# A change to a kernel

A Trainium2 kernel in raw Bass. Each change is traced through the code before it is run; then its result is given, and at the end why.

## The kernel

This version passes the check below. Parts that the changes do not touch are left out, as marked.

~~~python
# ... lines 1 to 5 stand in the diff
ALU = mybir.AluOpType
ACT = mybir.ActivationFunctionType
AX = mybir.AxisListType.X
F32 = mybir.dt.float32
BF16 = mybir.dt.bfloat16
U32 = mybir.dt.uint32
I32 = mybir.dt.int32
P = 128
N, D = 2048, 512
NT = N // P
DC = D // P
NB = 512
# ... lines 18 to 20 left out
HEADS, HID = 8, 64
HP = HEADS // 2
ALPHA = 0.2
BIG = float(2**53)
NW = 1024
# ... lines 26 to 28 left out
CAP = int(1.25 * N * K1 / E1)
SLOTS = E1 * CAP
CT = [min(P, CAP - j) for j in range(0, CAP, P)]
NCT = len(CT)
def layernorm_block(nc, c, tag, transposed, rows=None):
    with ExitStack() as ctx:
# ... lines 35 to 38 left out
        if rows is None:
            rows = ctx.enter_context(nc.sbuf_tensor(f"ln_rows{tag}", [P, NT, D], F32))
        banks = [ctx.enter_context(nc.psum_tensor(f"ln_ps{tag}{i}", [P, DC, P], F32)) for i in range(4)]
# ... lines 42 to 46 left out
        turned = nc.alloc_semaphore(f"ln_turned{tag}")
# ... lines 48 to 86 left out
def load_block(nc, c, x, consts):
    arrived = nc.alloc_semaphore("start_arrived")
    with nc.Block() as block:
        @block.sync
        def _(sp):
            sp.dma_start(c.X[:, :, :], x.rearrange("(t p) d -> p t d", p=P)).then_inc(arrived, 16)
            for sb, dram in consts:
                sp.dma_start(sb[:, :], dram).then_inc(arrived, 16)
            sp.wait_ge(arrived, 16 * (1 + len(consts)))
# ... lines 96 to 99 left out
        sums = ctx.enter_context(nc.sbuf_tensor("deg_sums", [P, 2, NT], F32))
        small = ctx.enter_context(nc.sbuf_tensor("deg_small", [P, 5, NT], F32))
        arrived = [nc.alloc_semaphore(f"deg_arrived{i}") for i in range(2)]
# ... lines 103 to 105 left out
        chain = nc.alloc_semaphore("deg_chain")
# ... lines 107 to 149 left out
def mix_block(nc, c, adj, adj_t, z, y, dinv):
    first = z is not None
    tag = "s" if first else "a"
    src = z if first else y
    with ExitStack() as ctx:
# ... lines 155 to 157 left out
        ps = [ctx.enter_context(nc.psum_tensor(f"mix_{tag}_ps{i}", [P, D], F32)) for i in range(2)]
        arrived = [nc.alloc_semaphore(f"mix_{tag}_arrived{i}") for i in range(2)]
# ... lines 160 to 166 left out
        with nc.Block() as block:
# ... lines 168 to 181 left out
            def _(dve):
# ... lines 183 to 187 left out
                def finish(i, s):
# ... lines 189 to 194 left out
                    else:
                        dve.tensor_tensor(c.X[:, t, :], ps[s][:, :], c.X[:, t, :], ALU.add).then_inc(bank_free, 1)
# ... lines 197 to 205 left out
                else:
                    with dve.Fori(0, NT // 2) as i:
# ... lines 208 to 210 left out
            def _(act):
                if not first:
                    return
                act.sem_inc(half_free, 2)
                with act.Fori(0, NT // 2) as i:
# ... lines 216 to 221 stand in the diff
            def _(pe):
                with pe.Fori(0, NT // 2) as i:
                    for s in range(2):
                        if first:
                            pe.wait_ge(panel_ready, 2 * i + s + 1)
                            pe.wait_ge(half_free, 2 * i + s + 1)
                        else:
                            pe.wait_ge(arrived[s], 16 * i + 16)
                            pe.wait_ge(bank_free, 2 * i + s + 1)
                        for k in range(NT):
                            mm = pe.matmul(ps[s][:, :], pa[s][:, k, :], src[:, k, :],
                                           start=(k == 0), stop=(k == NT - 1))
                        mm.then_inc(product, 1)
def moe0_block(nc, c, xt, router_w, router_b, w1, b1, w2, b2):
    with ExitStack() as ctx:
        def sb(name, shape, dt=F32):
            return ctx.enter_context(nc.sbuf_tensor(f"m0_{name}", shape, dt))
# ... lines 239 to 255 left out
        psh = [ctx.enter_context(nc.psum_tensor(f"m0_h{i}", [P, NB], F32)) for i in range(4)]
        pso = [ctx.enter_context(nc.psum_tensor(f"m0_o{i}", [P, NB], F32)) for i in range(4)]
        s = lambda name: nc.alloc_semaphore(f"m0_{name}")
        small_in, logits, chain, expd = s("small_in"), s("logits"), s("chain"), s("expd")
# ... lines 260 to 263 left out
        TPB = NB // P
        STEPS = 2 * NBS
        with nc.Block() as block:
# ... lines 267 to 278 left out
            def _(pe):
# ... lines 280 to 317 left out
                with pe.Fori(0, E0 // 2) as i:
                    for v in range(STEPS):
# ... lines 320 to 322 left out
                        if v == NBS:
                            pe.wait_ge(o_ready, NT + (STEPS * i + NBS) * TPB)
                            pe.sem_inc(w_free, 1)
                    outs(i, STEPS - 1)
                    pe.wait_ge(o_ready, NT + (STEPS * i + STEPS) * TPB)
                    pe.sem_inc(w_free, 1)
            @block.scalar
            def _(act):
                act.wait_ge(chain, 3)
                act.activation(ex[:, :, :], lg[:, :, :], ACT.Exp).then_inc(expd, 1)
                act.wait_ge(turned, 1)
                for q in range(4):
                    ins = act.activation(RT[:, q * NB:(q + 1) * NB], psh[q][0:E0, :], ACT.Copy)
                ins.then_inc(rt_ready, 1)
                with act.Fori(0, E0 // 2) as i:
                    for v in range(STEPS):
# ... lines 339 to 344 stand in the diff
            @block.vector
            def _(dve):
                dve.sem_inc(o_free, 4)
                n = [0]
                def link(ins):
                    n[0] += 1
                    ins.then_inc(chain, 1)
                    dve.wait_ge(chain, n[0])
# ... lines 353 to 366 left out
                iota = c.iota[:, 0:E0].unsqueeze(1).broadcast_to([P, NT, E0])
# ... lines 368 to 389 left out
def project_block(nc, c, xt, w, a_rows, wh, src, dst):
    with ExitStack() as ctx:
        ws = ctx.enter_context(nc.sbuf_tensor("pr_w", [P, DC, D], F32))
        ar = ctx.enter_context(nc.sbuf_tensor("pr_a", [P, 2, D], F32))
        prod = [ctx.enter_context(nc.sbuf_tensor(f"pr_prod{i}", [P, D], F32)) for i in range(2)]
        ps = [ctx.enter_context(nc.psum_tensor(f"pr_ps{i}", [P, D], F32)) for i in range(4)]
        arrived, done, copied = (nc.alloc_semaphore(f"pr_{n}") for n in ("arrived", "done", "copied"))
        multiplied, reduced = (nc.alloc_semaphore(f"pr_{n}") for n in ("multiplied", "reduced"))
        with nc.Block() as block:
            @block.sync
            def _(sp):
                sp.dma_start(ws[:, :, :], w.rearrange("(k p) f -> p k f", p=P)).then_inc(arrived, 16)
                for j in range(2):
                    sp.dma_start(ar[:, j, :], a_rows[j:j + 1, :].broadcast_to([P, D])).then_inc(arrived, 16)
            @block.tensor
            def _(pe):
                pe.wait_ge(arrived, 48)
                for t in range(NT):
                    if t >= 4:
                        pe.wait_ge(copied, t - 3)
                    for k in range(DC):
                        mm = pe.matmul(ps[t % 4][:, :], xt[:, k, t * P:(t + 1) * P], ws[:, k, :],
                                       start=(k == 0), stop=(k == DC - 1))
                    mm.then_inc(done, 1)
            @block.scalar
# ... lines 415 to 421 stand in the diff
                for t in range(NT):
                    dve.wait_ge(copied, t + 1)
                    for j, to in enumerate((src, dst)):
# ... lines 425 to 431 stand in the diff
                                          ALU.add).then_inc(reduced, 1)
def rows_out(nc, c, ctx, tag, parts):
    sbs = [ctx.enter_context(nc.sbuf_tensor(f"rows{tag}{j}", [f.shape[1], N], dt)) for j, (f, dt, _) in enumerate(parts)]
    banks = [ctx.enter_context(nc.psum_tensor(f"rows{tag}_ps{i}", [32, NB], F32)) for i in range(4)]
    turned, copied, stored = (nc.alloc_semaphore(f"rows{tag}_{n}") for n in ("turned", "copied", "stored"))
    with nc.Block() as block:
        @block.tensor
        def _(pe):
            for j, (f, _, _) in enumerate(parts):
                r = f.shape[1]
                for q in range(N // NB):
                    if j:
                        pe.wait_ge(copied, (j - 1) * (N // NB) + q + 1)
                    for m in range(NB // P):
                        mm = pe.transpose(banks[q][0:r, m * P:(m + 1) * P], f[:, :, q * (NB // P) + m], c.ident[:, :])
                    mm.then_inc(turned, 1)
        @block.vector
        def _(dve):
            for j, (f, _, _) in enumerate(parts):
                r = f.shape[1]
                for q in range(N // NB):
                    dve.wait_ge(turned, j * (N // NB) + q + 1)
                    dve.tensor_copy(sbs[j][:, q * NB:(q + 1) * NB], banks[q][0:r, :]).then_inc(copied, 1)
        @block.sync
        def _(sp):
            for j, (_, _, to) in enumerate(parts):
                sp.wait_ge(copied, (j + 1) * (N // NB))
                sp.dma_start(to, sbs[j][:, :]).then_inc(stored, 16)
            sp.wait_ge(stored, 16 * len(parts))
def neighbour_max_block(nc, c, adj, dst_rows, maxd):
    with ExitStack() as ctx:
# ... lines 463 to 465 left out
        sums = ctx.enter_context(nc.sbuf_tensor("nm_sums", [P, N], F32))
# ... lines 467 to 470 left out
        with nc.Block() as block:
            @block.sync
            def _(sp):
                def load(t, s):
                    sp.dma_start(a[s][:, :], adj[bass.ds(t * P, P), :]).then_inc(a_in[s], 16)
                load(0, 0)
                load(1, 1)
                for h in range(HEADS):
                    sp.dma_start(dst_bc[:, h, :], dst_rows[h:h + 1, :].broadcast_to([P, N])).then_inc(dst_in, 16)
# ... lines 480 to 484 left out
            def _(dve):
                dve.wait_ge(dst_in, 16 * HEADS)
                with dve.Fori(0, NT // 2) as i:
                    for s in range(2):
                        dve.wait_ge(a_in[s], 16 * i + 16)
                        dve.tensor_scalar(masks[s][:, :], a[s][:, :], 0.0, -BIG / ALPHA, ALU.is_le, ALU.mult).then_inc(masked, 1)
                        for h in range(HEADS):
                            dve.wait_ge(dst_in, 16 * HEADS)
                            if h:
# ... lines 494 to 499 stand in the diff
                        dve.wait_ge(maxed, (2 * i + s + 1) * HEADS)
                        dve.tensor_copy(maxd[:, :, bass.ds(2 * i + s, 1)], acc[s][:, :].unsqueeze(2)).then_inc(kept, 1)
def row_terms_block(nc, c, src, dst, maxd, s8, d8, v):
# ... lines 503 to 509 stand in the diff
            def _(dve):
                n = [0]
                def link(ins):
                    n[0] += 1
                    ins.then_inc(chain, 1)
                    dve.wait_ge(chain, n[0])
# ... lines 516 to 529 stand in the diff
        mask = sb("mask", [P, NT, N], BF16)
        work = sb("work", [P, 8, NW])
        arg = [work[:, i, :] for i in range(4)]
        pr = [work[:, 4 + i, :] for i in range(4)]
# ... lines 534 to 685 stand in the diff
        hid = [ctx.enter_context(nc.sbuf_tensor(f"en_h{j}", [P, dims[j + 1] // P, NB], F32)) for j in range(3)]
        psh = [ctx.enter_context(nc.psum_tensor(f"en_ph{i}", [P, NB], F32)) for i in range(2)]
# ... lines 688 to 708 stand in the diff
                        need = max(m - 1, q * len(hidden) + (0 if j == 0 else [h[0] for h in hidden].index(j)))
                        if need:
                            pe.wait_ge(h_done, need)
                        for k in range(dims[j] // P):
                            rhs = encs[:, b * HP + k, at_q] if j == 0 else hid[j - 1][:, k, :]
                            mm = pe.matmul(psh[m % 2][:, :], w[j][:, k, o * P:(o + 1) * P], rhs,
                                           start=(k == 0), stop=(k == dims[j] // P - 1))
                        mm.then_inc(h_ready, 1)
                    pe.wait_ge(h_done, (q + 1) * len(hidden))
                    for t in range(TPB):
                        pe.wait_ge(o_free, q * TPB + t + 1)
                        for k in range(M3 // P):
                            mm = pe.matmul(pso[t][:, :], hid[2][:, k, t * P:(t + 1) * P], w[3][:, k, :],
                                           start=(k == 0), stop=(k == M3 // P - 1))
# ... lines 723 to 728 stand in the diff
                        m = q * len(hidden) + x
                        act.wait_ge(h_ready, m + 1)
                        act.activation(hid[j][:, o, :], psh[m % 2][:, :], ACT.Relu, bias=bias[j][:, o:o + 1]).then_inc(h_done, 1)
# ... lines 732 to 737 stand in the diff
                for t in range(NT):
                    dve.wait_ge(biased, t + 1)
                    dve.wait_ge(o_ready, t + 1)
                    dve.tensor_tensor(c.X[:, t, :], pso[t % 4][:, :], c.X[:, t, :], ALU.add).then_inc(o_free, 1)
def attention_stage(nc, c, dram):
    with ExitStack() as st:
        def sb(name, shape):
# ... lines 745 to 757 stand in the diff
                project_block(nc, c, xt, dram["w_heads"], dram["a_rows"], wh, src, dst)
            with ExitStack() as pre:
                rows_out(nc, c, pre, "d", [(dst, F32, dst_rows)])
# ... lines 761 to 769 stand in the diff
            return ctx.enter_context(nc.sbuf_tensor(f"r_{name}", shape, dt))
        wg = sb("wg", [P, DC, E1])
        before, ones, first_slot = sb("before", [P, P]), sb("ones", [P, P]), sb("first_slot", [P, E1])
        tokens = sb("tokens", [P, NT])
        zero = sb("zero", [1, D])
        sc, hot, mask, places = sb("sc", [P, NT, E1]), sb("hot", [P, K1, NT, E1]), sb("mask", [P, NT, E1]), sb("places", [P, NT, E1])
# ... lines 776 to 783 left out
        psl = ctx.enter_context(nc.psum_tensor("r_psl", [P, NT, E1], F32))
        pst = ctx.enter_context(nc.psum_tensor("r_pst", [P, NT, E1], F32))
        ps1 = [ctx.enter_context(nc.psum_tensor(f"r_ps1_{i}", [P, NB], F32)) for i in range(2)]
        ps3 = [ctx.enter_context(nc.psum_tensor(f"r_ps3_{i}", [P, NB], F32)) for i in range(2)]
        pso = [ctx.enter_context(nc.psum_tensor(f"r_pso{i}", [P, NB], F32)) for i in range(2)]
        s = lambda name: nc.alloc_semaphore(f"r_{name}")
        small_in, sw_in, stored, filled, scattered = s("small_in"), s("sw_in"), s("stored"), s("filled"), s("scattered")
        logits, expd, chain, counted, zeroed = s("logits"), s("expd"), s("chain"), s("counted"), s("zeroed")
        h_ready, gated, h_done, o_ready, o_free = s("h_ready"), s("gated"), s("h_done"), s("o_ready"), s("o_free")
        TPB = NB // P
# ... lines 794 to 865 left out
                def link(ins):
                    n[0] += 1
                    ins.then_inc(chain, 1)
                    dve.wait_ge(chain, n[0])
# ... lines 870 to 939 left out
def experts_block(nc, c, dram, xp, oe, slot_tokens):
    with ExitStack() as ctx:
        def sb(name, shape, dt=F32):
            return ctx.enter_context(nc.sbuf_tensor(f"e_{name}", shape, dt))
# ... lines 944 to 953 left out
        ps1 = [ctx.enter_context(nc.psum_tensor(f"e_ps1_{i}", [P, NB], F32)) for i in range(2)]
        ps3 = [ctx.enter_context(nc.psum_tensor(f"e_ps3_{i}", [P, NB], F32)) for i in range(2)]
        pso = [ctx.enter_context(nc.psum_tensor(f"e_pso{i}", [P, D], F32)) for i in range(2)]
# ... lines 957 to 961 left out
        turned, copied = s("turned"), s("copied")
        h_ready, gated, h_done, o_ready, o_done = s("h_ready"), s("gated"), s("h_done"), s("o_ready"), s("o_done")
        HALF = E1 // 2
        with nc.Block() as block:
            @block.sync
            def _(sp):
# ... lines 968 to 972 left out
                def store(i, u):
                    sp.wait_ge(o_done, 2 + (2 * i + u + 1) * NCT)
                    at = (2 * i + u) * CAP
                    whole = CAP // P
                    sp.dma_start(oe[bass.ds(at, whole * P), :].rearrange("(j p) d -> p j d", p=P), res[u][:, 0:whole, :]).then_inc(res_out[u], 16)
                    sp.dma_start(oe[bass.ds(at + whole * P, CAP - whole * P), :], res[u][0:CT[-1], whole, :]).then_inc(res_out[u], 16)
                    sp.wait_ge(res_out[u], 32 * i + 32)
                    sp.sem_inc(res_free, 1)
                sp.sem_inc(res_free, 2)
                load(0, 0)
                load(0, 1)
                with sp.Fori(0, HALF - 1) as i:
                    for u in range(2):
                        sp.wait_ge(o_ready, (2 * i + u + 1) * NCT)
                        load(i + 1, u)
                        store(i, u)
                for u in range(2):
                    store(HALF - 1, u)
            @block.gpsimd
            def _(pool):
                pool.wait_ge(idx_ready, NCT)
                def gather(i, u):
                    e = 2 * i + u
                    for j, r in enumerate(CT):
                        pool.tensor_copy(idn[u][0:r, j:j + 1], idx[0:r, j, bass.ds(e, 1)]).then_inc(idn_ready, 1)
# ... lines 998 to 1003 stand in the diff
                gather(0, 1)
                with pool.Fori(0, HALF - 1) as i:
                    for u in range(2):
                        pool.wait_ge(turned, (2 * i + u + 1) * NCT)
                        gather(i + 1, u)
            @block.tensor
            def _(pe):
                pe.wait_ge(tok_in, 16)
                for j, r in enumerate(CT):
                    mm = pe.transpose(ps1[0][0:r, j * P:j * P + E1], tok[:, j * P:j * P + r], c.ident[0:E1, 0:E1])
                mm.then_inc(tok_turned, 1)
                with pe.Fori(0, HALF) as i:
                    for u in range(2):
                        for j, r in enumerate(CT):
                            pe.wait_ge(tok_in, 16)
# ... lines 1019 to 1024 stand in the diff
                    for u in range(2):
                        pe.wait_ge(w_in[u], 48 * i + 48)
                        pe.wait_ge(copied, 2 + (2 * i + u + 1) * NCT)
                        for f in range(DC):
                            pe.wait_ge(h_done, (2 * i + u) * DC + f + 1)
                            for j, ps in enumerate((ps1, ps3)):
                                for k in range(DC):
                                    mm = pe.matmul(ps[f % 2][:, 0:CAP], w[u][j][:, k, f * P:(f + 1) * P], xet[u][:, k, :],
                                                   start=(k == 0), stop=(k == DC - 1))
                            mm.then_inc(h_ready, 1)
                    for u in range(2):
                        pe.wait_ge(h_done, 2 + (2 * i + u + 1) * DC)
                        for j, r in enumerate(CT):
                            pe.wait_ge(o_done, (2 * i + u) * NCT + j + 1)
                            for f in range(DC):
                                mm = pe.matmul(pso[(u * NCT + j) % 2][0:r, :], hid[u][:, f, j * P:j * P + r], w[u][2][:, f, :],
                                               start=(f == 0), stop=(f == DC - 1))
                            mm.then_inc(o_ready, 1)
# ... lines 1043 to 1072 left out
def combine_block(nc, c, oe, dest, weight, out):
    RING = 8
    with ExitStack() as ctx:
        got = [ctx.enter_context(nc.sbuf_tensor(f"c_got{i}", [P, D], F32)) for i in range(RING)]
        got_in = [nc.alloc_semaphore(f"c_got_in{i}") for i in range(RING)]
        added, stored = nc.alloc_semaphore("c_added"), nc.alloc_semaphore("c_stored")
# ... lines 1079 to 1102 left out
def moe1_stage(nc, c, dram, out):
# ... lines 1104 to 1106 left out
    with ExitStack() as st:
        dest = st.enter_context(nc.sbuf_tensor("m1_dest", [P, K1, NT], U32))
        weight = st.enter_context(nc.sbuf_tensor("m1_weight", [P, K1, NT], F32))
        with ExitStack() as pre:
            rows = pre.enter_context(nc.sbuf_tensor("m1_rows", [P, NT, D], F32))
            xt = pre.enter_context(nc.sbuf_tensor("m1_xt", [P, DC, N], F32))
            layernorm_block(nc, c, "3", xt, rows)
            route_block(nc, c, rows, xt, dram, xp, oe, slot_tokens, dest, weight)
        experts_block(nc, c, dram, xp, oe, slot_tokens)
# ... lines 1116 to 1118 left out
def build(nc, upto, dram, out, start=0):
    c = Shared()
    with ExitStack() as ctx:
        def sb(name, shape, dt=F32):
            return ctx.enter_context(nc.sbuf_tensor(name, shape, dt))
# ... lines 1124 to 1140 stand in the diff
                layernorm_block(nc, c, "1", xt)
                moe0_block(nc, c, xt, dram["L0_ffn_router_w"], dram["L0_ffn_router_b"], dram["w1_0"],
                           dram["b1_0"], dram["w2_0"], dram["L0_ffn_b2"])
        if start < 3 and upto >= 3:
            attention_stage(nc, c, dram)
        if upto >= 4:
            moe1_stage(nc, c, dram, out)
        if upto < 4:
            stored = nc.alloc_semaphore("stored")
            with nc.Block() as block:
                @block.sync
                def _(sp):
                    sp.dma_start(out.rearrange("(t p) d -> p t d", p=P), c.X[:, :, :]).then_inc(stored, 16)
                    sp.wait_ge(stored, 16)
def layouts(np, inp):
    a = {k: np.ascontiguousarray(inp[k]) for k in ("x", "adj", "L0_ffn_router_w", "L0_ffn_router_b", "L0_ffn_b2")}
    a["adj_t"] = np.ascontiguousarray(inp["adj"].T)
    a["w1_0"] = np.ascontiguousarray(inp["L0_ffn_W1"]).reshape(E0 * D, F0)
    a["w2_0"] = np.ascontiguousarray(inp["L0_ffn_W2"]).reshape(E0 * F0, D)
# ... lines 1160 to 1166 stand in the diff
        a[f"enc_w{j}"] = np.ascontiguousarray(inp[f"L1_gnn_W{j + 1}"].T)
        b = inp[f"L1_gnn_b{j + 1}"]
        a[f"enc_b{j}"] = np.ascontiguousarray(b.reshape(-1, P).T) if j < 3 else np.ascontiguousarray(b)
    a["wg_t"] = np.ascontiguousarray(inp["L1_ffn_wg"].T)
    for j in (1, 2, 3):
        a[f"w{j}_1"] = np.ascontiguousarray(inp[f"L1_ffn_w{j}"]).reshape(E1 * D, D)
        a[f"sw{j}"] = np.ascontiguousarray(inp[f"L1_ffn_sw{j}"])
    a["c_before"] = np.triu(np.ones((P, P), np.float32), 1)
    a["c_ones"] = np.ones((P, P), np.float32)
# ... lines 1176 to 1179 left out
def kernel(**inputs):
# ... lines 1181 to 1186 left out
    dram = {k[3:]: nc.dram_tensor(k, v.shape, _mybir.dt.from_np(v.dtype), kind="ExternalInput").ap() for k, v in arrays.items()}
# ... lines 1188 to 1190 left out
~~~

## The check

Each version is built for the chip and then run in the instruction-level simulator with its race detector on. The run must end, and the outputs must be finite and agree with the reference within bounds. A version can fail by a data race, a semaphore race, a deadlock, NaN or inf, wrong values, a read of memory that it has not written, or a refusal by the build. The simulator fills memory that was never written with NaN and refuses most reads of bytes that still belong to an earlier tile.

## Change 1, to the kernel above

~~~diff
--- before.py
+++ after.py
@@ -1,5 +1,4 @@
 from contextlib import ExitStack
-import ml_dtypes
 import numpy as np
 import concourse.bass as bass
 from concourse import mybir
@@ -216,6 +215,7 @@
                     for s in range(2):
                         act.wait_ge(arrived[s], 32)
                         act.wait_ge(halved, 2 * i + s + 1)
+                        act.sem_inc(c.passed, 1)
                         act.activation(y[:, 2 * i + s, :], half[s][:, :], ACT.Copy,
                                        scale=dinv[:, bass.ds(2 * i + s, 1)]).then_inc(half_free, 1)
             @block.tensor
@@ -339,6 +339,7 @@
                         for h in range(HC0):
                             act.wait_ge(small_in, 64)
                             act.wait_ge(h_ready, (STEPS * i + v) * HC0 + h + 1)
+                            act.sem_inc(c.passed, 1)
                             bias = b1s[:, bass.ds((2 * i + v // NBS) * HC0 + h, 1)]
                             act.activation(ht[v % 2][:, h, :], psh[(v % 2) * HC0 + h][:, :], ACT.Gelu,
                                            bias=bias).then_inc(h_done, 1)
@@ -415,7 +416,8 @@
             def _(act):
                 for t in range(NT):
                     act.wait_ge(done, t + 1)
-                    act.activation(wh[:, t, :], ps[t % 4][:, :], ACT.Copy).then_inc(copied, 1)
+                    act.activation(wh[:, t, 0:D], ps[t % 4][:, :], ACT.Copy)
+                    act.activation(wh[:, t, D:D + HID], ps[t % 4][:, 0:HID], ACT.Copy).then_inc(copied, 1)
             @block.vector
             def _(dve):
                 dve.wait_ge(arrived, 48)
@@ -425,7 +427,7 @@
                         m = 2 * t + j
                         if m >= 2:
                             dve.wait_ge(reduced, m - 1)
-                        dve.tensor_tensor(prod[j][:, :], wh[:, t, :], ar[:, j, :], ALU.mult).then_inc(multiplied, 1)
+                        dve.tensor_tensor(prod[j][:, :], wh[:, t, 0:D], ar[:, j, :], ALU.mult).then_inc(multiplied, 1)
                     for j, to in enumerate((src, dst)):
                         dve.wait_ge(multiplied, 2 * t + j + 1)
                         dve.tensor_reduce(to[:, :, t], prod[j][:, :].rearrange("p (h d) -> p h d", d=HID), AX,
@@ -494,6 +496,7 @@
                                 dve.wait_ge(maxed, (2 * i + s) * HEADS + h)
                             else:
                                 dve.wait_ge(masked, 2 * i + s + 1)
+                            dve.sem_inc(c.passed, 1)
                             dve.tensor_tensor_reduce(out=sums[:, :], in0=dst_bc[:, h, :], in1=masks[s][:, :], scale=1.0,
                                                      scalar=-3.0e38, op0=ALU.add, op1=ALU.max,
                                                      accum_out=acc[s][:, h:h + 1]).then_inc(maxed, 1)
@@ -503,7 +506,6 @@
     with ExitStack() as ctx:
         s = ctx.enter_context(nc.sbuf_tensor("rt_s", [P, HEADS, NT], F32))
         m = ctx.enter_context(nc.sbuf_tensor("rt_m", [P, HEADS, NT], F32))
-        part = ctx.enter_context(nc.sbuf_tensor("rt_part", [P, HEADS, NT], BF16))
         chain = nc.alloc_semaphore("rt_chain")
         with nc.Block() as block:
             @block.vector
@@ -516,14 +518,13 @@
                 al = lambda t: t[:, :, :]
                 link(dve.tensor_tensor(al(s), al(src), al(maxd), ALU.add))
                 link(dve.scalar_tensor_tensor(out=al(m), in0=al(s), scalar=ALPHA, in1=al(s), op0=ALU.mult, op1=ALU.max))
-                link(dve.scalar_tensor_tensor(out=al(s), in0=al(src), scalar=ALPHA, in1=al(m), op0=ALU.mult, op1=ALU.subtract))
+                link(dve.scalar_tensor_tensor(out=al(v), in0=al(src), scalar=ALPHA, in1=al(m), op0=ALU.mult, op1=ALU.subtract))
                 link(dve.tensor_scalar(al(s8), al(src), 1.0 - ALPHA, None, ALU.mult))
                 link(dve.tensor_scalar(al(d8), al(dst), ALPHA - 1.0, None, ALU.mult))
-                for j in range(3):
-                    link(dve.tensor_copy(al(part), al(s)))
-                    link(dve.tensor_copy(v[:, j * HEADS:(j + 1) * HEADS, :], al(part)))
-                    link(dve.tensor_tensor(al(s), al(s), al(part), ALU.subtract))
-def attention_block(nc, c, adj_t, wh, dst, d8, s8_rows, v_rows, enc):
+def attention_block(nc, c, adj_t, wh, dst, d8, s8_rows, v_rows, sums, weights):
+    MASK_STEPS = 4
+    POOLED = MASK_STEPS - 1
+    TAIL_AT, NEXT_AT = 6, 8
     with ExitStack() as ctx:
         def sb(name, shape, dt=F32):
             return ctx.enter_context(nc.sbuf_tensor(f"at_{name}", shape, dt))
@@ -534,152 +535,141 @@
         at = [work[:, 2 * i:2 * i + 2, :].rearrange("p a n -> p (a n)") for i in range(2)]
         whc = [sb(f"whc{i}", [P, NT, P]) for i in range(2)]
         s8 = [sb(f"s8_{i}", [P, NW]) for i in range(2)]
-        vr = [sb(f"vr{i}", [3, NW], BF16) for i in range(2)]
-        ones3 = sb("ones3", [3, P], BF16)
-        rec = sb("rec", [P, NW])
-        hn = sb("hn", [P, NW])
-        low = rec
-        enc_tile = sb("enc_tile", [P, NW])
-        psa = [ctx.enter_context(nc.psum_tensor(f"at_psa{i}", [P, NW], F32)) for i in range(2)]
+        vb = [sb(f"v{i}", [P, NW]) for i in range(2)]
+        stage = [sb(f"stage{i}", [P, NW]) for i in range(2)]
         pso = [ctx.enter_context(nc.psum_tensor(f"at_pso{i}", [P, NW], F32)) for i in range(2)]
         s = lambda name: nc.alloc_semaphore(f"at_{name}")
         at_in = [s("at_in0"), s("at_in1")]
         rows_in = [s("rows_in0"), s("rows_in1")]
-        mask_ready, ones_ready, whc_ready, ones3_ready = s("mask_ready"), s("ones_ready"), s("whc_ready"), s("ones3_ready")
-        sum_ready, arg_ready, pr_ready, pr_used, head_done = s("sum_ready"), s("arg_ready"), s("pr_ready"), s("pr_used"), s("head_done")
-        pso_free, chain, elu_in, elu_out = s("pso_free"), s("chain"), s("elu_in"), s("elu_out")
-        enc_ready, enc_stored, enc_free = s("enc_ready"), s("enc_stored"), s("enc_free")
+        mask_ready, ones_ready, whc_ready = s("mask_ready"), s("ones_ready"), s("whc_ready")
+        arg_ready, pooled, self_masked, pr_ready, pr_used = s("arg_ready"), s("pooled"), s("self_masked"), s("pr_ready"), s("pr_used")
+        pso_free, staged, stage_free, stored = s("pso_free"), s("staged"), s("stage_free"), s("stored")
         NBW = N // NW
         W2 = NW // NB
         PAIR = 2 * NT
-        order = [(b, 2 * i + u) for b in range(NBW) for i in range(HP) for u in range(2)]
+        order = [(b, h) for b in range(NBW) for h in range(HEADS)]
+        flat = lambda a: a[:, :, :].rearrange("p h t -> p (h t)")
         with nc.Block() as block:
             @block.sync
             def _(sp):
+                sp.sem_inc(stage_free, 3)
                 for t in range(NT):
                     if t >= 2:
                         sp.wait_ge(mask_ready, t - 1)
                     sp.dma_start(at[t % 2], adj_t[t * P:(t + 1) * P, :]).then_inc(at_in[t % 2], 16)
+                def store(n):
+                    b, h = order[n]
+                    mine, other = (n % 2) * HID, (1 - n % 2) * HID
+                    sp.wait_ge(staged, n + 2)
+                    sp.dma_start(sums[n * HID:(n + 1) * HID, :], stage[n % 2][mine:mine + HID, :]).then_inc(stored, 16)
+                    sp.dma_start(weights[n:n + 1, :], stage[n % 2][other:other + 1, :]).then_inc(stored, 16)
+                    sp.wait_ge(stored, 32 * (n + 1))
+                    sp.sem_inc(stage_free, 1)
                 for n, (b, h) in enumerate(order):
                     if n >= 2:
-                        sp.wait_ge(arg_ready, 2 + NT * (n - 1))
+                        sp.wait_ge(arg_ready, NT * (n - 1))
                     cols = slice(b * NW, (b + 1) * NW)
                     sp.dma_start(s8[n % 2][:, :], s8_rows[h:h + 1, cols].broadcast_to([P, NW])).then_inc(rows_in[n % 2], 16)
-                    sp.dma_start(vr[n % 2][:, :], v_rows.rearrange("(j h) n -> j h n", h=HEADS)[:, h, cols]).then_inc(rows_in[n % 2], 16)
+                    sp.dma_start(vb[n % 2][:, :], v_rows[h:h + 1, cols].broadcast_to([P, NW])).then_inc(rows_in[n % 2], 16)
+                    if n >= 2:
+                        store(n - 2)
+                for n in range(len(order) - 2, len(order)):
+                    store(n)
             @block.gpsimd
             def _(pool):
-                pool.sem_inc(enc_free, 1)
                 pool.memset(whc[0][:, :, HID:P], 1.0).then_inc(ones_ready, 1)
                 pool.memset(whc[1][:, :, 0:HID], 1.0).then_inc(ones_ready, 1)
-                def store(pair):
-                    pool.wait_ge(enc_ready, pair + 1)
-                    pool.dma_start(enc[pair * P:(pair + 1) * P, :], enc_tile[:, :]).then_inc(enc_stored, 16)
-                    pool.wait_ge(enc_stored, 16 * (pair + 1))
-                    pool.sem_inc(enc_free, 1)
-                for n, (b, h) in enumerate(order):
-                    if n >= 2:
-                        pool.wait_ge(head_done, n - 1)
-                    u = n % 2
-                    pool.tensor_copy(whc[u][:, :, u * HID:(u + 1) * HID], wh[:, :, h * HID:(h + 1) * HID]).then_inc(whc_ready, 1)
-                    if n >= 3 and u:
-                        store(n // 2 - 1)
-                store(len(order) // 2 - 1)
+                pool.wait_ge(mask_ready, NT)
+                with pool.Fori(0, NBW) as b:
+                    with pool.Fori(0, HP) as i:
+                        for k in range(PAIR):
+                            if k % MASK_STEPS == POOLED:
+                                continue
+                            pool.wait_ge(arg_ready, PAIR * (HP * b + i) + k + 1)
+                            pool.tensor_tensor(arg[k % 4], arg[k % 4], mask[:, k % NT, bass.ds(b * NW, NW)], ALU.add).then_inc(pooled, 1)
             @block.tensor
             def _(pe):
                 pe.wait_ge(ones_ready, 2)
-                pe.wait_ge(ones3_ready, 1)
-                pe.wait_ge(mask_ready, NT)
-                def sums(b, i, k):
-                    u, t = k // NT, k % NT
-                    if t == 0:
-                        pe.wait_ge(rows_in[u], 32 * (HP * b + i) + 32)
-                    pe.wait_ge(arg_ready, PAIR * (HP * b + i) + k + 1)
-                    for q in range(W2):
-                        at_q = slice(q * NB, (q + 1) * NB)
-                        pe.matmul(psa[k % 2][:, at_q], c.ident_bf[:, :], mask[:, t, bass.ds(b * NW + q * NB, NB)], start=True, stop=False)
-                        mm = pe.matmul(psa[k % 2][:, at_q], ones3[:, :], vr[u][:, at_q], start=False, stop=True)
-                    mm.then_inc(sum_ready, 1)
-                def weigh(b, i, k):
-                    u, t = k // NT, k % NT
-                    g = PAIR * (HP * b + i) + k
-                    if t == 0:
-                        pe.wait_ge(whc_ready, 2 * (HP * b + i) + u + 1)
-                        pe.wait_ge(pso_free, 2 * (HP * b + i) + u + 1)
-                    pe.wait_ge(pr_ready, g + 5)
-                    for q in range(W2):
-                        at_q = slice(q * NB, (q + 1) * NB)
-                        mm = pe.matmul(pso[u][:, at_q], whc[u][:, t, :], pr[k % 4][:, at_q],
-                                       start=(t == 0), stop=(t == NT - 1))
-                    mm.then_inc(pr_used, 1)
-                    if t == NT - 1:
-                        pe.wait_ge(pr_used, g + 5)
-                        pe.sem_inc(head_done, 1)
                 with pe.Fori(0, NBW) as b:
                     with pe.Fori(0, HP) as i:
-                        sums(b, i, 0)
-                        sums(b, i, 1)
                         for k in range(PAIR):
-                            weigh(b, i, k)
-                            if k + 2 < PAIR:
-                                sums(b, i, k + 2)
+                            u, t = k // NT, k % NT
+                            if t == 0:
+                                pe.wait_ge(whc_ready, 2 * (HP * b + i) + u + 1)
+                                pe.wait_ge(pso_free, 2 * (HP * b + i) + u + 1)
+                            pe.wait_ge(pr_ready, PAIR * (HP * b + i) + k + 5)
+                            for q in range(W2):
+                                at_q = slice(q * NB, (q + 1) * NB)
+                                mm = pe.matmul(pso[u][:, at_q], whc[u][:, t, :], pr[k % 4][:, at_q],
+                                               start=(t == 0), stop=(t == NT - 1))
+                            mm.then_inc(pr_used, 1)
             @block.scalar
             def _(act):
                 act.sem_inc(pr_ready, 4)
+                def take(u, head):
+                    act.activation(whc[u][:, :, u * HID:(u + 1) * HID], wh[:, :, bass.ds(head * HID, HID)],
+                                   ACT.Copy).then_inc(whc_ready, 1)
+                def tail(u, count):
+                    act.wait_ge(pr_used, NT * count + 4)
+                    act.wait_ge(stage_free, count + 1)
+                    act.activation(stage[u][:, :], pso[u][:, :], ACT.Copy).then_inc(pso_free, 1)
+                act.activation(whc[0][:, :, 0:HID], wh[:, :, 0:HID], ACT.Copy).then_inc(whc_ready, 1)
+                act.wait_ge(mask_ready, NT + 1)
                 with act.Fori(0, NBW) as b:
                     with act.Fori(0, HP) as i:
                         for k in range(PAIR):
-                            g = PAIR * (HP * b + i) + k
-                            act.wait_ge(mask_ready, NT)
-                            act.wait_ge(arg_ready, g + 3)
-                            act.wait_ge(pr_used, g + 1)
+                            u, t = k // NT, k % NT
+                            pair = HP * b + i
+                            if k % MASK_STEPS == POOLED:
+                                act.wait_ge(self_masked, (PAIR // MASK_STEPS) * pair + k // MASK_STEPS + 1)
+                            else:
+                                act.wait_ge(pooled, (PAIR - PAIR // MASK_STEPS) * pair + k - k // MASK_STEPS + 1)
+                            act.wait_ge(pr_used, PAIR * pair + k + 1)
+                            act.sem_inc(c.passed, 1)
                             act.activation(pr[k % 4], arg[k % 4], ACT.Exp,
-                                           bias=dst[:, :, :].rearrange("p h t -> p (h t)")[:, bass.ds((2 * i + k // NT) * NT + k % NT, 1)]
-                                           ).then_inc(pr_ready, 1)
-                        act.wait_ge(elu_in, HP * b + i + 1)
-                        act.activation(low[:, :], low[:, :], ACT.Exp).then_inc(elu_out, 1)
+                                           bias=flat(dst)[:, bass.ds((2 * i + u) * NT + t, 1)]).then_inc(pr_ready, 1)
+                            if t == TAIL_AT:
+                                tail(1 - u, 2 * pair + u)
+                                act.wait_ge(pso_free, 2 * pair + u + 2)
+                                act.sem_inc(staged, 1)
+                            if t == NEXT_AT:
+                                act.wait_ge(pso_free, 2 * pair + u + 2)
+                                act.sem_inc(c.passed, 1)
+                                take(1 - u, 2 * i + u + 1)
+                tail(1, HEADS * NBW)
+                act.wait_ge(pso_free, HEADS * NBW + 2)
+                act.sem_inc(staged, 1)
             @block.vector
             def _(dve):
-                dve.sem_inc(arg_ready, 2)
-                dve.sem_inc(pso_free, 2)
                 dve.sem_inc(pr_used, 4)
-                dve.memset(ones3[:, :], 1.0).then_inc(ones3_ready, 1)
+                dve.sem_inc(pso_free, 1)
                 for t in range(NT):
                     dve.wait_ge(at_in[t % 2], 16 * (t // 2 + 1))
                     dve.tensor_scalar(mask[:, t, :], at[t % 2], 0.0, -BIG, ALU.is_le, ALU.mult).then_inc(mask_ready, 1)
-                def normalise(b, i, u):
-                    n = 2 * (HP * b + i) + u
-                    mine, other = slice(u * HID, (u + 1) * HID), slice((1 - u) * HID, (2 - u) * HID)
-                    dve.wait_ge(head_done, n + 1)
-                    dve.reciprocal(rec[mine, :], pso[u][other, :]).then_inc(chain, 1)
-                    dve.wait_ge(chain, 3 * (HP * b + i) + u + 1)
-                    dve.tensor_tensor(hn[mine, :], pso[u][mine, :], rec[mine, :], ALU.mult).then_inc(pso_free, 1)
-                    dve.wait_ge(pso_free, n + 3)
+                dve.memset(pso[1][:, :], 0.0).then_inc(mask_ready, 1)
+                dve.wait_ge(mask_ready, NT + 1)
                 with dve.Fori(0, NBW) as b:
                     with dve.Fori(0, HP) as i:
                         for k in range(PAIR):
                             g = PAIR * (HP * b + i) + k
-                            dve.wait_ge(sum_ready, g + 1)
+                            u = k // NT
                             dve.wait_ge(pr_ready, g + 1)
                             if k % NT == 0:
-                                dve.wait_ge(rows_in[k // NT], 32 * (HP * b + i) + 32)
+                                dve.wait_ge(rows_in[u], 32 * (HP * b + i) + 32)
                             dve.scalar_tensor_tensor(
-                                out=arg[k % 4], in0=s8[k // NT][:, :],
-                                scalar=d8[:, :, :].rearrange("p h t -> p (h t)")[:, bass.ds((2 * i + k // NT) * NT + k % NT, 1)],
-                                in1=psa[k % 2][:, :], op0=ALU.max, op1=ALU.add).then_inc(arg_ready, 1)
-                            if k == NT + 4:
-                                normalise(b, i, 0)
-                        normalise(b, i, 1)
-                        dve.tensor_scalar(low[:, :], hn[:, :], 0.0, None, ALU.min).then_inc(elu_in, 1)
-                        dve.wait_ge(elu_in, HP * b + i + 1)
-                        dve.tensor_scalar(hn[:, :], hn[:, :], 0.0, -1.0, ALU.max, ALU.add).then_inc(chain, 1)
-                        dve.wait_ge(chain, 3 * (HP * b + i) + 3)
-                        dve.wait_ge(elu_out, HP * b + i + 1)
-                        dve.wait_ge(enc_free, HP * b + i + 1)
-                        dve.tensor_tensor(enc_tile[:, :], hn[:, :], low[:, :], ALU.add).then_inc(enc_ready, 1)
-def encoder_block(nc, c, enc, ws, bs):
+                                out=arg[k % 4], in0=s8[u][:, :], scalar=flat(d8)[:, bass.ds((2 * i + u) * NT + k % NT, 1)],
+                                in1=vb[u][:, :], op0=ALU.max, op1=ALU.add).then_inc(arg_ready, 1)
+                            if k % MASK_STEPS == POOLED:
+                                dve.wait_ge(arg_ready, g + 1)
+                                dve.tensor_tensor(arg[k % 4], arg[k % 4], mask[:, k % NT, bass.ds(b * NW, NW)], ALU.add).then_inc(self_masked, 1)
+def encoder_block(nc, c, sums, weights, reciprocals, ws, bs):
+    TILES = N // NW * HP
     dims = (D, M1, M2, M3)
     with ExitStack() as ctx:
-        encs = ctx.enter_context(nc.sbuf_tensor("en_enc", [P, N // NW * HP, NW], F32))
+        encs = ctx.enter_context(nc.sbuf_tensor("en_enc", [P, TILES, NW], F32))
+        rec = ctx.enter_context(nc.sbuf_tensor("en_rec", [P, TILES, NW], F32))
+        low = [ctx.enter_context(nc.sbuf_tensor(f"en_low{i}", [P, NW], F32)) for i in range(2)]
+        den = ctx.enter_context(nc.sbuf_tensor("en_den", [P, N // NW * HEADS * NW // P], F32))
         w = [ctx.enter_context(nc.sbuf_tensor(f"en_w{j}", [P, dims[j] // P, dims[j + 1] if j < 3 else D], F32)) for j in range(4)]
         bias = [ctx.enter_context(nc.sbuf_tensor(f"en_b{j}", [P, dims[j + 1] // P], F32)) for j in range(3)]
         b4 = ctx.enter_context(nc.sbuf_tensor("en_b4", [P, D], F32))
@@ -688,21 +678,34 @@
         pso = [ctx.enter_context(nc.psum_tensor(f"en_po{i}", [P, NB], F32)) for i in range(4)]
         s = lambda name: nc.alloc_semaphore(f"en_{name}")
         arrived, h_ready, h_done, o_ready, o_free, biased = (s(n) for n in ("arrived", "h_ready", "h_done", "o_ready", "o_free", "biased"))
+        den_in, inverted, rec_out, mean, halves, exped = (s(n) for n in ("den_in", "inverted", "rec_out", "mean", "halves", "exped"))
+        rec_in = [s("rec_in0"), s("rec_in1")]
+        enc_ready = s("enc_ready")
         hidden = [(j, o) for j in range(3) for o in range(dims[j + 1] // P)]
         TPB = NB // P
         with nc.Block() as block:
             @block.sync
             def _(sp):
+                sp.dma_start(den[:, :], weights.rearrange("r (a n) -> (r a) n", n=den.shape[1])).then_inc(den_in, 16)
+                sp.dma_start(encs[:, :, :], sums.rearrange("(a p) n -> p a n", p=P)).then_inc(arrived, 16)
+                sp.wait_ge(inverted, 1)
+                sp.dma_start(reciprocals.rearrange("r (a n) -> (r a) n", n=den.shape[1]), den[:, :]).then_inc(rec_out, 16)
+                sp.wait_ge(rec_out, 16)
+                for j in range(TILES):
+                    for u in range(2):
+                        r = 2 * j + u
+                        sp.dma_start(rec[u * HID:(u + 1) * HID, j, :], reciprocals[r:r + 1, :].broadcast_to([HID, NW])).then_inc(rec_in[j % 2], 16)
                 for j in range(4):
                     sp.dma_start(w[j][:, :, :], ws[j].rearrange("(k p) o -> p k o", p=P)).then_inc(arrived, 16)
                 for j in range(3):
                     sp.dma_start(bias[j][:, :], bs[j]).then_inc(arrived, 16)
-                sp.dma_start(encs[:, :, :], enc.rearrange("(a p) n -> p a n", p=P)).then_inc(arrived, 16)
                 sp.dma_start(b4[:, :], bs[3].rearrange("(a n) -> a n", a=1).broadcast_to([P, D])).then_inc(arrived, 16)
             @block.tensor
             def _(pe):
                 pe.wait_ge(arrived, 144)
                 for q in range(N // NB):
+                    if q % (NW // NB) == 0:
+                        pe.wait_ge(enc_ready, (q // (NW // NB) + 1) * HP)
                     b, at_q = q // (NW // NB), slice((q % (NW // NB)) * NB, (q % (NW // NB) + 1) * NB)
                     for x, (j, o) in enumerate(hidden):
                         m = q * len(hidden) + x
@@ -723,6 +726,9 @@
                         mm.then_inc(o_ready, 1)
             @block.scalar
             def _(act):
+                for j in range(TILES):
+                    act.wait_ge(halves, j + 1)
+                    act.activation(low[j % 2][:, :], low[j % 2][:, :], ACT.Exp).then_inc(exped, 1)
                 act.wait_ge(arrived, 144)
                 for q in range(N // NB):
                     for x, (j, o) in enumerate(hidden):
@@ -732,6 +738,23 @@
             @block.vector
             def _(dve):
                 dve.sem_inc(o_free, 4)
+                dve.wait_ge(den_in, 16)
+                dve.reciprocal(den[:, :], den[:, :]).then_inc(inverted, 1)
+                dve.wait_ge(arrived, 16)
+                def elu_end(j):
+                    dve.wait_ge(exped, j + 1)
+                    dve.scalar_tensor_tensor(out=encs[:, j, :], in0=low[j % 2][:, :], scalar=-1.0, in1=encs[:, j, :],
+                                             op0=ALU.add, op1=ALU.max).then_inc(enc_ready, 1)
+                for j in range(TILES):
+                    dve.wait_ge(rec_in[j % 2], 32 * (j // 2 + 1))
+                    dve.tensor_tensor(encs[:, j, :], encs[:, j, :], rec[:, j, :], ALU.mult).then_inc(mean, 1)
+                    if j:
+                        elu_end(j - 1)
+                    dve.wait_ge(mean, j + 1)
+                    if j >= 2:
+                        dve.wait_ge(enc_ready, j - 1)
+                    dve.tensor_scalar(low[j % 2][:, :], encs[:, j, :], 0.0, None, ALU.min).then_inc(halves, 1)
+                elu_end(TILES - 1)
                 dve.wait_ge(arrived, 144)
                 for t in range(NT):
                     dve.tensor_tensor(c.X[:, t, :], c.X[:, t, :], b4[:, :], ALU.add).then_inc(biased, 1)
@@ -745,13 +768,14 @@
             return st.enter_context(nc.sbuf_tensor(f"ga_{name}", shape, F32))
         dst_rows = nc.dram_tensor("ga_dst_rows", [HEADS, N], F32).ap()
         s8_rows = nc.dram_tensor("ga_s8_rows", [HEADS, N], F32).ap()
-        enc = nc.dram_tensor("ga_enc", [N // NW * HP * P, NW], F32).ap()
-        v_rows = nc.dram_tensor("ga_v_rows", [3 * HEADS, N], BF16).ap()
+        v_rows = nc.dram_tensor("ga_v_rows", [HEADS, N], F32).ap()
+        sums = nc.dram_tensor("ga_sums", [N // NW * D, NW], F32).ap()
+        weights, reciprocals = (nc.dram_tensor(f"ga_{n}", [N // NW * HEADS, NW], F32).ap() for n in ("weights", "reciprocals"))
         src, dst, maxd = (sb(n, [P, HEADS, NT]) for n in ("src", "dst", "maxd"))
         s8, d8 = (sb(n, [P, HEADS, NT]) for n in ("s8", "d8"))
-        v = sb("v", [P, 3 * HEADS, NT])
+        v = sb("v", [P, HEADS, NT])
         with ExitStack() as whs:
-            wh = whs.enter_context(nc.sbuf_tensor("ga_wh", [P, NT, D], F32))
+            wh = whs.enter_context(nc.sbuf_tensor("ga_wh", [P, NT, D + HID], F32))
             with ExitStack() as pre:
                 xt = pre.enter_context(nc.sbuf_tensor("ga_xt", [P, DC, N], F32))
                 layernorm_block(nc, c, "2", xt)
@@ -761,9 +785,9 @@
             neighbour_max_block(nc, c, dram["adj"], dst_rows, maxd)
             row_terms_block(nc, c, src, dst, maxd, s8, d8, v)
             with ExitStack() as pre:
-                rows_out(nc, c, pre, "s", [(s8, F32, s8_rows), (v, BF16, v_rows)])
-            attention_block(nc, c, dram["adj_t"], wh, dst, d8, s8_rows, v_rows, enc)
-        encoder_block(nc, c, enc, [dram[f"enc_w{j}"] for j in range(4)], [dram[f"enc_b{j}"] for j in range(4)])
+                rows_out(nc, c, pre, "s", [(s8, F32, s8_rows), (v, F32, v_rows)])
+            attention_block(nc, c, dram["adj_t"], wh, dst, d8, s8_rows, v_rows, sums, weights)
+        encoder_block(nc, c, sums, weights, reciprocals, [dram[f"enc_w{j}"] for j in range(4)], [dram[f"enc_b{j}"] for j in range(4)])
 def route_block(nc, c, rows, xt, dram, xp, oe, slot_tokens, dest, weight):
     with ExitStack() as ctx:
         def sb(name, shape, dt=F32):
@@ -998,6 +1022,7 @@
                     for j, r in enumerate(CT):
                         pool.wait_ge(idx_ready, NCT)
                         pool.wait_ge(idn_ready, e * NCT + j + 1)
+                        pool.sem_inc(c.passed, 1)
                         pool.indirect_dma_start(out=xe[u][0:r, j, :], out_offset=None, in_=xp,
                                                 in_offset=bass.IndirectOffsetOnAxis(ap=idn[u][0:r, j:j + 1], axis=0)).then_inc(x_in[u], 16)
                 gather(0, 0)
@@ -1019,6 +1044,7 @@
                             if j == 0:
                                 pe.wait_ge(x_in[u], 16 * NCT * i + 16 * NCT)
                             pe.wait_ge(copied, (2 * i + u) * NCT + j + 1)
+                            pe.sem_inc(c.passed, 1)
                             for k in range(DC):
                                 mm = pe.transpose(pst[(u * NCT + j) % 2][:, k, 0:r], xe[u][0:r, j, k * P:(k + 1) * P], c.ident[0:r, 0:r])
                             mm.then_inc(turned, 1)
@@ -1124,17 +1150,17 @@
         c.X = sb("X", [P, NT, D])
         c.ident = sb("ident", [P, P])
         c.iota = sb("iota", [P, E1])
-        c.ident_bf = sb("ident_bf", [P, P], BF16)
-        load_block(nc, c, dram["x"], [(c.ident, dram["c_ident"]), (c.ident_bf, dram["c_ident_bf"]), (c.iota, dram["c_iota"])])
+        c.passed = nc.alloc_semaphore("passed")
+        load_block(nc, c, dram["x"], [(c.ident, dram["c_ident"]), (c.iota, dram["c_iota"])])
         if start < 1:
-          with ExitStack() as st:
-            xn = st.enter_context(nc.sbuf_tensor("g0_xn", [P, NT, D], F32))
-            y = st.enter_context(nc.sbuf_tensor("g0_y", [P, NT, D], F32))
-            dinv = st.enter_context(nc.sbuf_tensor("g0_dinv", [P, NT], F32))
-            layernorm_block(nc, c, "0", None, xn)
-            degree_block(nc, c, dram["adj"], dram["adj_t"], xn, dinv)
-            mix_block(nc, c, dram["adj"], dram["adj_t"], xn, y, dinv)
-            mix_block(nc, c, dram["adj"], dram["adj_t"], None, y, dinv)
+            with ExitStack() as st:
+                xn = st.enter_context(nc.sbuf_tensor("g0_xn", [P, NT, D], F32))
+                y = st.enter_context(nc.sbuf_tensor("g0_y", [P, NT, D], F32))
+                dinv = st.enter_context(nc.sbuf_tensor("g0_dinv", [P, NT], F32))
+                layernorm_block(nc, c, "0", None, xn)
+                degree_block(nc, c, dram["adj"], dram["adj_t"], xn, dinv)
+                mix_block(nc, c, dram["adj"], dram["adj_t"], xn, y, dinv)
+                mix_block(nc, c, dram["adj"], dram["adj_t"], None, y, dinv)
         if start < 2 and upto >= 2:
             with ExitStack() as st:
                 xt = st.enter_context(nc.sbuf_tensor("m0_xt", [P, DC, N], F32))
@@ -1160,7 +1186,6 @@
     a["b1_0"] = np.ascontiguousarray(inp["L0_ffn_b1"].reshape(E0 * HC0, P).T)
     a["c_ident"] = np.eye(P, dtype=np.float32)
     a["c_iota"] = np.tile(np.arange(E1, dtype=np.float32), (P, 1))
-    a["c_ident_bf"] = np.eye(P, dtype=ml_dtypes.bfloat16)
     a["w_heads"] = np.ascontiguousarray(inp["L1_gnn_W"].transpose(1, 0, 2)).reshape(D, HEADS * HID)
     a["a_rows"] = np.stack([inp["L1_gnn_a1"].reshape(-1), inp["L1_gnn_a2"].reshape(-1)])
     for j in range(4):
~~~

### Trace

1. The hunks in order.
 - The ml_dtypes import goes.
 - `act.sem_inc(c.passed, 1)` and its kin are added in mix, moe0, neighbour_max, attention and experts.
 - project writes `wh` as 576 columns.
 - row_terms writes `v` directly in F32.
 - attention drops the PSUM `psa` sums. The pool or DVE now adds the mask in SBUF, ACT copies `whc` and evacuates `pso` into `stage`, and SP stores to `sums` and `weights`.
 - encoder gains `rec`, `low`, `den` and the semaphores `den_in`, `inverted`, `rec_out`, `mean`, `halves`, `exped`, `rec_in[2]`, `enc_ready`.
 - stage tensors and `v_rows` are resized, and `c.ident_bf` goes.

2. `c.passed` is allocated in build before any block. No printed line waits on it, so its mixed increments can satisfy nothing.

3. Project: the first copy into `wh[:, t, 0:D]` has no increment; the second carries `copied`. ScalarE is strict FIFO, and both read the same bank before PE reuses it at `copied >= t - 3`. DVE reads only 0:D. Columns 512:576 duplicate head 0.

4. row_terms: `v` = ALPHA*src - m goes through `link`, so each result is awaited. `rows_out` transposes 8 rows of `v` into F32; the destination `[HEADS, N]` F32 matches. No name `part` or `ident_bf` survives in printed code.

5. SBUF during attention, bytes per partition: X 32768, ident 512, six small tensors 3072, wh 16*576*4 = 36864, mask 65536, work 32768, whc 16384, s8 8192, vb 8192, stage 8192. That is 212480, plus iota. The limit is about 224 - 16 = 208 KiB = 212992. It fits by a few hundred bytes, which is tight. PSUM: two `pso` of 4 KiB are 4 banks.

6. Attention arguments: does the mask addition race with reuse? DVE at g writes `arg[g%4]` after `pr_ready >= g+1`; at g = 4 that means exp 0 finished. Pool waits `arg_ready >= 32*pair+k+1`. ACT waits `24*pair + k - k//4 + 1`: k = 0 gives 1, k = 2 gives 3, k = 4 gives 4, k = 30 gives 24. Step k = 3 is DVE's, with `self_masked >= 1`, and k = 31 needs 8. The counts agree, and DVE waits for its own `arg_ready` before the in-place add. All operands are in SBUF, so pool can reach them.

7. PE and pr slots: exp g waits `pr_used >= g+1`, with 4 seeded, so matmul step g-4 is complete. PE waits g+5 on `pr_ready`. The seeds come before any engine increment that depends on them.

8. `pso`: `pso_free` starts at 1. Head 0 needs 1. At t = 6 of head 0, `tail(1, 0)` waits `pr_used >= 4`, copies the memset `pso[1]`, and brings it to 2. Head 1 needs 2. Head 2 needs 3, from `tail(0, 1)`. The last `tail(1, 16)` reaches 18, matching the wait. The memset is covered by ACT's `mask_ready >= 17`. No bank is shared between the copy and PE.

9. `whc`: head n+1's copy at t = 8 follows `tail`, which had `pr_used >= 16n+4`, so head n-1 has stopped reading that slot. `take(0, 8)` reads columns 512:576, the duplicate from step 3, so batch two starts with head 0. Initial ACT writes and pool memsets are disjoint in columns.

10. Stage: `tail` count 3 rewrites `stage[0]` needing `stage_free >= 4`, that is, store 0 done. Store n waits `staged >= n+2`. The final tail needs 17 = 3 + 14 stores, and store 13 runs after load 15. Load n waits `arg_ready >= 16(n-1)`, store n-2 waits for a tail within head n-1, whose rows were already loaded. No cycle. The row halves (0 and 64) match ones and data.

11. Encoder arithmetic: max(exp(min(x,0)) - 1, x) is ELU. `low[j%2]` is rewritten only after `enc_ready >= j-1`. `weights` as 128 rows of 128 columns equals `den`. The values look right if the inputs have landed. M1 to M3 are not printed, so no space total there can be formed.

12. Does `dve.wait_ge(arrived, 16)` prove that `encs` landed? SP issues the `encs` DMA with `arrived` and never awaits it. It waits only `inverted >= 1` and `rec_out >= 16`, then issues the reciprocals and the weight DMAs `w[j]`, which also increment `arrived`. Nothing makes those issues follow DVE's wait. DVE increments `inverted` before reaching that wait. Could `w[0]`'s per-engine increments and part of `encs`'s add to 16 while `encs` (32 KiB per partition) is still arriving? The Trainium skill's page "DMA: Bandwidth & Descriptors" says that two in-flight DMAs sharing a semaphore can fill the count early, and that completion is not FIFO per issuing engine. The wait can be met by different increments unless SP's `rec_out >= 16` already shows that `encs` has landed.

13. The same question for `rec_in`: j = 0, 2, 4, 6 all increment `rec_in[0]`, two DMAs each, issued with no wait in between. DVE at j = 0 waits 32 of a final 128. The DMA of j = 2 can contribute before j = 0's second half is complete. DVE then reads `rec[:, 0, :]`. No line orders j = 2's DMA after DVE's wait. Only the last value, 128, would be conclusive.

14. Comparison inside this code: `at_in[t%2]` is guarded by `mask_ready >= t-1`, `rows_in` by `arg_ready`, and PE's `arrived >= 144` is a full total. Those waits are sound, whereas those of step 13 have partial thresholds with later increments unguarded.

15. Weighing: attention traces clean, with tight space (step 5) as a lesser risk. The encoder's `rec_in` thresholds are ambiguous on the printed lines, which is a semaphore race; the associated data read of `rec` is its consequence. The simulator's own timing might deliver the right values, but its race detector is expected to object to the wait. The forecast is a semaphore race, with some chance that DMAs on one queue are treated as ordered and the version passes.

Verdict before the run: it fails with a semaphore race (chance of passing: 35 in 100).

### Result

The version failed with a semaphore race.

~~~text
SemaphoreRace: DVE (I-4716) waits for semaphore $203 en_rec_in0 >= 32, which can be met by SP (I-4503) (incremented it to 16), SP (I-4504) (incremented it to 32) and also by SP (I-4507) (incremented it to 48), SP (I-4508) (incremented it to 64): on hardware the wait may pass after either.
~~~

## Trying a fix

Step 13 found it: DVE I-4716 waits for tile 0's 32 on `rec_in[0]`, supplied by SP I-4503 and I-4504, while tile 2's I-4507 and I-4508 follow unguarded. Holding SP on `mean` orders them, and delays step 12's weight loads past `arrived >= 16` too, without new semaphores.

~~~diff
--- before.py
+++ after.py
@@ -693,4 +693,6 @@
                 sp.wait_ge(rec_out, 16)
                 for j in range(TILES):
+                    if j >= 2:
+                        sp.wait_ge(mean, j - 1)
                     for u in range(2):
                         r = 2 * j + u
~~~

`mean >= j - 1` follows DVE's `rec_in` wait for tile j-2, so tile j cannot fill it early. The last hold, `mean >= 6`, follows DVE's `arrived >= 16` and precedes the weight loads. DVE needs only tiles already released, so no cycle forms; totals stay 128 per `rec_in` and 144 for `arrived`. No semaphore or memory is added. A wrong value or a later fault may still have been hidden, but the traced counts favour a pass. Chance of passing: 85 in 100.

The patched version passed the check.

The run confirms that holding SP on `mean` closes the reported race; the patched version was not run on a chip. The patch cures the fault. It gives up having all `rec` loads in flight together, and starts the weight and bias loads only after six tiles are multiplied. The printed lines show no further place to mend.

## Why change 1 failed

The rule that decides is that a wait that counts DMA increments, as here, is refused when an increment it did not count is ordered neither after the wait nor after the increments it did count. The page "DMA: Bandwidth & Descriptors" gives the reason on the chip: the count can fill before the earlier data has landed.

Before the change the encoder had no `rec` loads, and its consumers waited for the full `arrived` total.

By that page a chip could be harmed: the multiply may read parts of `rec[:, 0, :]` that have not arrived.

The trace in hindsight. Step 13 decided it. Step 5 left out iota, whose E1 is not printed; its sum of 212480 recounts correctly. The message does not name the wait of step 12, and that wait is sound: by the page "DMA: Bandwidth & Descriptors" an increment lands after every earlier write from its SDMA engine, so `rec_out >= 16` shows SP that `encs` has landed before it issues the weight loads. In the patched version, besides, `mean` rises only after `dve.wait_ge(arrived, 16)`, and the weight loads stand behind the loop that waits for `mean`. The doubt in step 15, whether DMAs on one queue count as ordered, is settled for their completion increments: this checker does not take those as ordered.

To carry over. When DMAs share a completion semaphore, and the consumer waits for a value below the final total, check that each increment which the wait does not count is ordered after that wait, or after the increments that it counts. A later DMA meets this if its issue waits for something the consumer signals after its own wait has passed, or for the full count of the earlier DMAs.
